# A change to a kernel

A Trainium2 kernel in raw Bass. Each change is traced through the code before it is run; then its result is given, and at the end why.

## The inputs

From the reference program:

~~~python
kernel_name = 'mk_adj_resnorm_d4_adj_r2_0e10b4'
~~~

The reference program's inputs, by name, type and shape:

~~~text
x: float32 [32, 256, 256]
adj: int32 [256, 256]
L0_gnn_W: float32 [256, 512]
L0_gnn_b: float32 [256]
L1_gnn_Wq: float32 [256, 256]
L1_gnn_bq: float32 [256]
L1_gnn_Wk: float32 [256, 256]
L1_gnn_bk: float32 [256]
L1_gnn_Wv: float32 [256, 256]
L1_gnn_bv: float32 [256]
L1_gnn_Wo: float32 [256, 256]
L1_gnn_bo: float32 [256]
L2_gnn_W: float32 [256, 256]
L2_gnn_a_src: float32 [256]
L2_gnn_a_dst: float32 [256]
L3_gnn_Wq: float32 [256, 256]
L3_gnn_bq: float32 [256]
L3_gnn_Wk: float32 [256, 256]
L3_gnn_bk: float32 [256]
L3_gnn_Wv: float32 [256, 256]
L3_gnn_bv: float32 [256]
L3_gnn_Wo: float32 [256, 256]
L3_gnn_bo: float32 [256]
~~~

## The kernel

This version passes the check below. Parts that the changes do not touch are left out, as marked.

~~~python
import concourse.bass as bass
from concourse import mybir
from contextlib import ExitStack
F32 = mybir.dt.float32
F32R = mybir.dt.float32r
I32 = mybir.dt.int32
ACT = mybir.ActivationFunctionType
ALU = mybir.AluOpType
AX = mybir.AxisListType
P = 128
B, N, D = 32, 256, 256
NT = N // P
DT = D // P
H = 8
DH = D // H
# ... lines 16 to 21 left out
WE = D + 2
HIGH, LOW = 0, 1
class Graph:
    def __init__(self, t, par):
        self.t, self.par = t, par
# ... lines 27 to 29 left out
    def has(self, n):
        return not isinstance(self.t, int) or 0 <= 2 * self.t + self.par + n < B
    def is_number(self, n):
        return isinstance(self.t, int) and 2 * self.t + self.par == n
    def count(self, k=1, c=0):
        return self.t * (2 * k) + (self.par * k + c)
    def turns(self, k=1, c=0):
        return self.t * k + c
def wait(eng, sem, value):
    if not isinstance(value, int) or value > 0:
        eng.wait_ge(sem, value)
HEAD = 6
def run_layers(eng, steps, opening, start, opened_after):
    for L, step in enumerate(steps):
# ... lines 44 to 49 left out
        with eng.Fori(0, (B - HEAD - 2) // 2) as t:
            step(Graph(t + HEAD // 2, 0))
            step(Graph(t + HEAD // 2, 1))
        for n in range(B - 2, B + 4):
# ... lines 54 to 58 left out
OPENED_AFTER = {(0, B - 1): [-2], (0, B): [-1], (1, B): [-2, -1], (2, B - 1): [-2], (2, B): [-1]}
TRANSFERS_OPENED_AFTER = {**OPENED_AFTER, (2, B): [], (2, B + 1): [-1]}
def graph_layers_kernel(nc, x, adj, L0_W, L0_b, L1_Wq, L1_bq, L1_Wk, L1_bk, L1_Wv, L1_bv, L1_Wo, L1_bo,
                        L2_W, L2_a_src, L2_a_dst,
                        L3_Wq, L3_bq, L3_Wk, L3_bk, L3_Wv, L3_bv, L3_Wo, L3_bo, out):
    ctx = ExitStack()
    with ctx:
        def sb(name, shape, dt=F32):
            return ctx.enter_context(nc.sbuf_tensor(name, shape, dt))
        def sem(name):
            return ctx.enter_context(nc.semaphore(name))
        x_res = sb("x_res", [P, B, NT * D])
        ident = sb("ident", [P, P])
        mask = sb("mask", [P, NT, N])
        row_any = sb("row_any", [P, NT])
        defined = sb("defined", [P, NT])
        deg = sb("deg", [P, NT])
# ... lines 76 to 82 stand in the diff
        bias_o = {L: sb(f"bias_o{L}", [P, D]) for L in (1, 3)}
        x_in = sb("x_in", [P, 2, NT * D])
        xt = [sb(f"xt_{p}", [P, DT, N], F32R) for p in "hl"]
        q_parts = sb("q_parts", [P, 2, DT, N], F32R)
        k_mixed = [sb(f"k_mixed{i}", [P, 2, DT, N], F32R) for i in range(2)]
        k_low_sb = sb("k_low_sb", [P, DT, N], F32R)
        qz = [sb(f"qz{i}", [P, HG, 2, DT, N], F32R) for i in range(2)]
        v_sb = sb("v_sb", [P, 2, NT, D])
        probs = sb("probs", [P, 4, NT, N])
        probs_t = sb("probs_t", [P, 4, NT * N])
        maxes = sb("maxes", [P, 2, NT])
        neg_max = sb("neg_max", [P, 2, 2 * H])
        sums = sb("sums", [P, 2, 2 * H])
        recip = sb("recip", [P, 2 * H])
        recip_rep = sb("recip_rep", [P, NT, D])
        recip_t = sb("recip_t", [P, DT, N])
        o_t = sb("o_t", [P, DT, N])
        o_parts = [sb(f"o_t_{p}", [P, DT, N], F32R) for p in "hl"]
# ... lines 101 to 107 stand in the diff
        stats = sb("stats", [P, NT, 6])
        mean_var = sb("mean_var", [P, NT, 2])
        var_eps = sb("var_eps", [P, NT])
        rstd = sb("rstd", [P, NT])
        minus_half = sb("minus_half", [P, NT])
        adj_t = [o_parts[p][:] for p in (HIGH, LOW)]
        mj_high, mj_low = k_mixed[1], q_parts
        deg_b = o_t
        y_pair = probs_t[:, 2:4, :].rearrange("p a (t d) -> p a t d", t=NT)
        ps = ctx.enter_context(nc.psum_tensor("ps", [P, 8, 512], F32))
        BANK_X, BANK_O, BANK_PROJ, BANK_S, BANK_PT = 0, 1, 2, 4, 6
        raw_names = ["0i", "0j", "1q", "1k", "1v", "1o", "3q", "3k", "3v", "3o"]
        raw_src = {"0i": L0_W[:, 0:D], "0j": L0_W[:, D:2 * D], "1q": L1_Wq, "1k": L1_Wk, "1v": L1_Wv,
                   "1o": L1_Wo, "3q": L3_Wq, "3k": L3_Wk, "3v": L3_Wv, "3o": L3_Wo}
        raw = {n: x_res[:, i, :].rearrange("p (t d) -> p t d", t=DT) for i, n in enumerate(raw_names)}
        raw2 = x_res[:, 10, :].rearrange("p (t d) -> p t d", t=DT)
# ... lines 124 to 128 left out
        va = x_res[:, 19, 0:4]
        bv_rep = {L: [xt[p][:, :, 0:P] if L == 1 else xt[p][:, :, P:2 * P] for p in (0, 1)]
# ... lines 131 to 157 left out
        def start_of_layer(eng, L):
            if L == 0:
                eng.wait_ge(prepared, 2)
            else:
                eng.wait_ge(layer_done[L - 1][0], 16 * (B // 2))
                eng.wait_ge(layer_done[L - 1][1], 16 * (B // 2))
        def part(eng):
            eng.sem_inc(apart, 1)
        def three_pass(pe_out, pairs):
            n = len(pairs) * 3
            i = 0
            for st, mv in pairs:
                for a, b in ((HIGH, HIGH), (HIGH, LOW), (LOW, HIGH)):
                    last = nc.tensor.matmul(pe_out, st[a], mv[b], start=(i == 0), stop=(i == n - 1))
                    i += 1
            return last
        N_RAW = len(raw_names)
        def prep_sync(sp):
            sp.dma_start(raw["0i"], raw_src["0i"].rearrange("(t p) d -> p t d", p=P)).then_inc(loaded("0i")[0], 16)
            sp.dma_start(adj_i, adj.rearrange("(t p) d -> p t d", p=P)).then_inc(adj_loaded, 16)
            for n in raw_names[1:]:
                sp.dma_start(raw[n], raw_src[n].rearrange("(t p) d -> p t d", p=P)).then_inc(loaded(n)[0], 16)
            sp.dma_start(raw2, L2_W.rearrange("(t p) d -> p t d", p=P)).then_inc(weight_loaded["2"], 16)
            for n, src in row_src.items():
                sp.dma_start(rows[n], src.partition_broadcast(P)).then_inc(rows_loaded, 16)
            for dst, src in ((bias_q[1], L1_bq), (bias_k[1], L1_bk), (bias_v[1], L1_bv),
                             (bias_q[3], L3_bq), (bias_k[3], L3_bk), (bias_v[3], L3_bv)):
                sp.dma_start(dst[:], src.rearrange("(t p) -> p t", p=P), allow_slow_non_contiguous=True).then_inc(rows_loaded, 16)
        columns = [(bv_rep[L][HIGH][:, dt, :], bv_rep[L][LOW][:, dt, :], bias_v[L][:, dt:dt + 1], P)
# ... lines 187 to 194 stand in the diff
            nc.gpsimd.affine_select(out=ident[:], in_=ident[:], compare_op=ALU.not_equal, fill=1.0, base=0,
                                    pattern=[[-1, P]], channel_multiplier=1).then_inc(ident_ready, 1)
            nc.gpsimd.memset(zeros, 0.0).then_inc(consts_ready, 1)
            nc.gpsimd.memset(minus_half[:], -0.5).then_inc(consts_ready, 1)
            for i in range(2):
                nc.gpsimd.memset(qz[i][:].bitcast(F32).rearrange("p a b c d -> p (a b c d)"), 0.0).then_inc(qz_zeroed, 1)
            for i, (high, low, col, n) in enumerate(columns):
                pool.wait_ge(column_high, i + 1)
                nc.gpsimd.tensor_scalar(low, high.bitcast(F32), col, -1.0, ALU.subtract, ALU.mult
                                        ).then_inc(column_low, 1)
            pool.wait_ge(column_low, len(columns))
            pool.sem_inc(prepared, 1)
            pool.wait_ge(prepared, 2)
        def prep_tensor(pe):
            pe.wait_ge(ident_ready, 2)
            for i, n in enumerate(raw_names):
                pe.wait_ge(*loaded(n))
                wait(pe, wt_low, i - 3)
                for dt in range(DT):
                    for ot in range(DT):
                        last = nc.tensor.transpose(ps[:, i % 4, dt * D + ot * P:dt * D + (ot + 1) * P],
                                                   raw[n][:, ot, dt * P:(dt + 1) * P], ident[:])
                last.then_inc(wt_transposed, 1)
            pe.wait_ge(prep_step, 1)
            for jt in range(NT):
                for it in range(NT):
                    last = nc.tensor.transpose(ps[:, 4, jt * N + it * P:jt * N + (it + 1) * P],
                                               adj_f[:, it, jt * P:(jt + 1) * P], ident[:])
# ... lines 223 to 225 left out
            for L in (1, 3):
                last = three_pass(ps[:, 5 + L // 2, 0:D],
                                  [([bv_rep[L][p][:, ct, :] for p in (0, 1)],
                                    [wt[(L, "o")][p][:, ct, :] for p in (0, 1)]) for ct in range(DT)])
            last.then_inc(bias_product, 1)
        def prep_scalar(act):
            for i, n in enumerate(raw_names):
                act.wait_ge(wt_transposed, i + 1)
                nc.scalar.activation(weight_dst(n, HIGH), ps[:, i % 4, :].rearrange("p (t d) -> p t d", t=DT),
                                     ACT.Copy).then_inc(wt_high, 1)
            act.wait_ge(consts_ready, 2)
            act.wait_ge(rows_loaded, 16 * 11)
            for i, (high, low, col, n) in enumerate(columns):
                if i == N_BV:
                    act.wait_ge(va_ready, 1)
                nc.scalar.activation(high, zeros[:, 0:n], ACT.Identity, bias=col).then_inc(column_high, 1)
        def prep_vector(dve):
# ... lines 243 to 249 left out
            for i, n in enumerate(raw_names):
                dve.wait_ge(wt_high, i + 1)
                nc.vector.tensor_tensor(weight_dst(n, LOW), ps[:, i % 4, :].rearrange("p (t d) -> p t d", t=DT),
                                        weight_dst(n, HIGH).bitcast(F32), ALU.subtract).then_inc(wt_low, 1)
            link(nc.vector.reduce_sum(deg[:], adj_f, AX.X))
            link(nc.vector.tensor_scalar(mask[:], adj_f, 0.0, MASKED, ALU.is_equal, ALU.mult))
            link(nc.vector.reduce_max(row_any[:], mask[:], AX.X))
# ... lines 257 to 260 left out
            link(nc.vector.tensor_copy(adj_t[HIGH].rearrange("p t n -> p (t n)"), ps[:, 4, :]))
            link(nc.vector.tensor_tensor(adj_t[LOW].rearrange("p t n -> p (t n)"), ps[:, 4, :],
                                         adj_t[HIGH].bitcast(F32).rearrange("p t n -> p (t n)"), ALU.subtract))
# ... lines 264 to 267 left out
            for i, row in enumerate(("asrc", "adst")):
                for dt in range(DT):
                    link(nc.vector.tensor_tensor_reduce(scratch, raw2[:, dt, :], rows[row], 1.0, 0.0,
                                                        ALU.mult, ALU.add, va[:, 2 * i + dt:2 * i + dt + 1]))
            dve.sem_inc(va_ready, 1)
            link(nc.vector.tensor_copy(w2[HIGH][:, :, 0:D], raw2))
            link(nc.vector.tensor_tensor(w2[LOW][:, :, 0:D], raw2, w2[HIGH][:, :, 0:D].bitcast(F32), ALU.subtract))
            dve.wait_ge(bias_product, 1)
            link(nc.vector.tensor_tensor(bias_o[1][:], ps[:, 5, 0:D], rows["bo1"], ALU.add))
            nc.vector.tensor_tensor(bias_o[3][:], ps[:, 6, 0:D], rows["bo3"], ALU.add).then_inc(prepared, 1)
        class Layer:
            def __init__(self, L, names):
                self.L = L
                if L != 2:
                    names = names + ["residual_ready"]
                shared = ["xt_ps", "xt_high", "xt_low", "y_ps", "y_summed", "y_stats", "y_var",
                          "var_eps_ready", "rstd_ready", "out_ready"]
                self.s = {n: sem(f"L{L}_{n}") for n in shared + names}
                self.x_loaded = [sem(f"L{L}_x_loaded{p}") for p in range(2)]
                self.stored = layer_done[L]
# ... lines 288 to 308 left out
            def pe_transpose_x(self, pe, g):
                pe.wait_ge(self.x_loaded[g.par], g.turns(16, 16))
                wait(pe, self.s["xt_low"], g.count())
                for dt in range(DT):
                    for nt in range(NT):
                        last = nc.tensor.transpose(
                            ps[:, BANK_X, dt * N + nt * P:dt * N + (nt + 1) * P],
                            x_in[:, g.par, nt * D + dt * P:nt * D + (dt + 1) * P], ident[:])
                last.then_inc(self.s["xt_ps"], 1)
            def act_xt_high(self, act, g, xt_used):
                act.wait_ge(self.s["xt_ps"], g.count(1, 1))
                wait(act, xt_used, g.count(1, 0 if self.L in (1, 3) else -1))
                nc.scalar.activation(self.xt(g)[HIGH].rearrange("p t n -> p (t n)"), ps[:, BANK_X, :], ACT.Copy
                                     ).then_inc(self.s["xt_high"], 1)
            def dve_xt_low(self, dve, g):
                dve.wait_ge(self.s["xt_high"], g.count(1, 1))
                nc.vector.tensor_tensor(self.xt(g)[LOW].rearrange("p t n -> p (t n)"), ps[:, BANK_X, :],
                                        self.xt(g)[HIGH].bitcast(F32).rearrange("p t n -> p (t n)"),
                                        ALU.subtract).then_inc(self.s["xt_low"], 1)
            def xt(self, g):
                if self.L in (1, 3) or g.par == 0:
                    return [xt[HIGH][:], xt[LOW][:]]
                return [k_mixed[0][:, HIGH], k_mixed[0][:, LOW]]
            def y(self, g):
                return y_pair[:, g.par] if self.L in (0, 2) else y_sb
            def dve_stats(self, dve, g):
                dve.wait_ge(self.s["y_summed"], g.count(1, 1))
# ... lines 336 to 346 left out
            def pool_rstd(self, pool, g):
                pool.wait_ge(self.s["y_var"], g.count(1, 1))
                part(pool)
                nc.gpsimd.tensor_scalar(var_eps[:], mean_var[:, :, 1], EPS, 1.0, ALU.add, ALU.mult
# ... lines 351 to 370 left out
            def act_normalize(self, act, g):
                act.wait_ge(self.s["shift_ready"], g.count(1, 1))
                wait(act, self.stored[g.par], g.turns(16))
                for nt in range(NT):
                    last = nc.scalar.activation(y_out[:, g.par, nt * D:(nt + 1) * D], self.y(g)[:, nt, :],
                                                ACT.Identity, bias=shift[:, nt:nt + 1], scale=rstd[:, nt:nt + 1])
                last.then_inc(self.s["out_ready"], 1)
            def x_of(self, g, tiles=slice(0, NT)):
                return x_res[:, bass.ds(g.count(), 1), tiles.start * D:tiles.stop * D].rearrange("p a n -> p (a n)")
            def pool_residual(self, pool, g, const):
                pool.wait_ge(self.x_loaded[g.par], g.turns(16, 16))
                part(pool)
                for nt in range(NT):
                    s = slice(nt * D, (nt + 1) * D)
                    last = nc.gpsimd.tensor_tensor(self.x_of(g, slice(nt, nt + 1)), x_in[:, g.par, s], const[nt],
                                                   ALU.add)
                last.then_inc(self.s["residual_ready"], 1)
        class MessagePassing(Layer):
            def __init__(self, L):
                super().__init__(L, ["m_ps", "mj_high_ready", "mj_low_ready", "mi_scaled",
                                     "neg_mean_ready", "shift_ready"])
# ... lines 392 to 406 left out
            def tensor(self, pe):
                S = self.s
                def products(g):
                    pe.wait_ge(S["xt_high"], g.count(1, 1))
                    pe.wait_ge(S["xt_low"], g.count(1, 1))
                    wait(pe, S["mi_scaled"], g.count(1, -1))
                    for nt in range(NT):
                        last = three_pass(ps[:, 2 + 2 * g.par + nt, :],
                                          [([self.xt(g)[p][:, kt, nt * P:(nt + 1) * P] for p in (0, 1)],
                                            [w0[p][:, kt, :] for p in (0, 1)]) for kt in range(DT)])
                    last.then_inc(S["m_ps"], 1)
                def mix(g):
                    pe.wait_ge(S["mj_low_ready"], g.count(1, 1))
                    wait(pe, S["y_summed"], g.count(1, -1))
                    mj = [mj_high[:, g.par], mj_low[:, g.par]]
                    for it in range(NT):
                        last = three_pass(ps[:, 6 + g.par, it * D:(it + 1) * D],
# ... lines 424 to 434 left out
            def scalar(self, act):
                S = self.s
                def step(g):
# ... lines 438 to 441 left out
                    if g.has(0):
                        act.wait_ge(S["m_ps"], g.count(1, 1))
                        wait(act, S["y_ps"], g.count(1, -1))
                        nc.scalar.activation(mj_high[:, g.par],
                                             ps[:, 2 + 2 * g.par:4 + 2 * g.par, D:2 * D], ACT.Copy
                                             ).then_inc(S["mj_high_ready"], 1)
                return step
            def vector(self, dve):
# ... lines 450 to 454 left out
                def scale_mi(g):
                    dve.wait_ge(S["residual_ready"], g.count(1, 1))
                    for nt in range(NT):
                        last = nc.vector.scalar_tensor_tensor(
                            out=probs[:, g.par, nt, :], in0=ps[:, 2 + 2 * g.par + nt, 0:D],
                            scalar=deg[:, nt:nt + 1], in1=self.x_of(g, slice(nt, nt + 1)),
                            op0=ALU.mult, op1=ALU.add)
                    last.then_inc(S["mi_scaled"], 1)
                def y_sum(g):
# ... lines 464 to 466 left out
                    nc.vector.tensor_tensor(self.y(g).rearrange("p t d -> p (t d)"), ps[:, 6 + g.par, :],
                                            probs[:, g.par, :, :].rearrange("p t d -> p (t d)"), ALU.add
                                            ).then_inc(S["y_summed"], 1)
# ... lines 470 to 479 left out
        class Attention(Layer):
            def __init__(self, L):
                super().__init__(L, ["q_ps", "k_ps", "v_ps", "q_high", "q_low", "k_high", "k_copied", "k_low", "v_ready",
                                     "scores_ps", "max_ready", "exp_ready",
                                     "pt_ps",
                                     "pt_even", "pt_odd",
                                     "pv_done",
                                     "recip_ready", "recip_rep_ready", "recip_t_ps", "recip_t_ready",
                                     "o_ready", "o_high", "o_low"])
                self.qz_ready = [sem(f"L{L}_qz_ready{p}") for p in range(2)]
                self.k_mixed_ready = [sem(f"L{L}_k_mixed_ready{p}") for p in range(2)]
            def sync(self, sp):
                S = self.s
                def spread_q(g):
                    if g.is_number(0):
# ... lines 495 to 497 left out
                    wait(sp, S["scores_ps"], g.count(H, -H))
                    for a in range(HG):
                        rows_a = slice(a * DH, (a + 1) * DH)
                        beside = slice((a ^ 1) * DH, ((a ^ 1) + 1) * DH)
# ... lines 502 to 504 left out
                        sp.dma_start(qz[g.par][beside, a, HIGH].bitcast(F32).rearrange("p t n -> p (t n)"),
                                     q_parts[rows_a, HIGH].bitcast(F32).rearrange("p t n -> p (t n)")
                                     ).then_inc(self.qz_ready[g.par], 16)
                def mix_k(g):
                    sp.wait_ge(S["k_low"], g.count(1, 1))
                    sp.wait_ge(S["k_copied"], g.count(1, 1))
                    for a in range(HG):
                        rows_a = slice(a * DH, (a + 1) * DH)
                        beside = slice((a ^ 1) * DH, ((a ^ 1) + 1) * DH)
# ... lines 514 to 516 left out
                def step(g):
                    if g.is_number(-2):
                        self.load(sp, g + 2)
                        self.load(sp, g + 3)
                    elif g.has(2) and not g.is_number(-1):
# ... lines 522 to 543 left out
            def tensor(self, pe):
                S = self.s
                W = {n: wt[(self.L, n)] for n in "qkvo"}
                def project_t(w, bank):
                    for ot in range(DT):
                        last = three_pass(ps[:, bank, ot * N:(ot + 1) * N],
                                          [([w[p][:, kt, ot * P:(ot + 1) * P] for p in (0, 1)],
                                            [xt[p][:, kt, :] for p in (0, 1)]) for kt in range(DT)])
                    return last
                def q(g):
                    pe.wait_ge(S["xt_high"], g.count(1, 1))
                    pe.wait_ge(S["xt_low"], g.count(1, 1))
                    wait(pe, S["v_ready"], g.count())
                    project_t(W["q"], BANK_PROJ).then_inc(S["q_ps"], 1)
                def k(g):
                    wait(pe, S["y_summed"], g.count(1, -2))
                    project_t(W["k"], BANK_PROJ + 1).then_inc(S["k_ps"], 1)
                def v(g, nt):
                    if nt == 0:
                        pe.wait_ge(S["q_low"], g.count(1, 1))
                    last = three_pass(ps[:, BANK_PROJ, nt * D:(nt + 1) * D],
                                      [([xt[p][:, kt, nt * P:(nt + 1) * P] for p in (0, 1)],
                                        [W["v"][p][:, kt, :] for p in (0, 1)]) for kt in range(DT)])
                    if nt == NT - 1:
                        last.then_inc(S["v_ps"], 1)
                def scores(g, h):
# ... lines 570 to 573 left out
                    wait(pe, S["max_ready"], g.count(H, h - 1))
                    for qt in range(NT):
                        for i in range(2):
                            last = nc.tensor.matmul(ps[:, BANK_S + h % 2, qt * N:(qt + 1) * N],
# ... lines 578 to 580 left out
                def transpose_probs(g, h):
                    pe.wait_ge(S["exp_ready"], g.count(H, h + 1))
                    wait(pe, S["pt_odd" if h % 2 else "pt_even"], g.count(H // 2, h // 2))
                    for kt in range(NT):
                        for qt in range(NT):
                            last = nc.tensor.transpose(
                                ps[:, BANK_PT + h % 2, kt * N + qt * P:kt * N + (qt + 1) * P],
                                probs[:, h % 4, qt, kt * P:(kt + 1) * P], ident[:])
                    last.then_inc(S["pt_ps"], 1)
                def pv(g, ot):
# ... lines 591 to 593 left out
                    pe.wait_ge(S["pt_even"], g.count(H // 2, 2 * ot + 2))
                    pe.wait_ge(S["pt_odd"], g.count(H // 2, 2 * ot + 2))
                    for kt in range(NT):
                        for a in range(HG):
                            h = ot * HG + a
                            last = nc.tensor.matmul(ps[a * DH:(a + 1) * DH, BANK_O, ot * N:(ot + 1) * N],
                                                    v_sb[:, g.par, kt, h * DH:(h + 1) * DH],
                                                    probs_t[:, h % 4, kt * N:(kt + 1) * N],
                                                    start=(kt == 0), stop=(kt == NT - 1))
                    last.then_inc(S["pv_done"], 1)
                def transpose_recip(g):
                    pe.wait_ge(S["recip_rep_ready"], g.count(1, 1))
                    wait(pe, S["recip_t_ready"], g.count())
                    if g.has(2):
                        pe.wait_ge(S["xt_low"], g.count(1, 3))
                    for ot in range(DT):
                        for qt in range(NT):
                            last = nc.tensor.transpose(
                                ps[:, BANK_X, ot * N + qt * P:ot * N + (qt + 1) * P],
                                recip_rep[:, qt, ot * P:(ot + 1) * P], ident[:])
                    last.then_inc(S["recip_t_ps"], 1)
                def project_out(g):
                    pe.wait_ge(S["o_high"], g.count(1, 1))
                    pe.wait_ge(S["o_low"], g.count(1, 1))
                    wait(pe, S["y_summed"], g.count())
                    if g.has(2):
                        pe.wait_ge(S["k_low"], g.count(1, 3))
                    for nt in range(NT):
                        last = three_pass(ps[:, BANK_PROJ + 1, nt * D:(nt + 1) * D],
                                          [([o_parts[p][:, ot, nt * P:(nt + 1) * P] for p in (0, 1)],
                                            [W["o"][p][:, ot, :] for p in (0, 1)]) for ot in range(DT)])
                    last.then_inc(S["y_ps"], 1)
                def step(g):
                    now, after, before = g.has(0), g.has(1), g.has(-1)
                    for h in range(H):
# ... lines 629 to 639 left out
                        if h < 2 and before:
                            transpose_probs(g + -1, H - 2 + h)
# ... lines 642 to 652 left out
            def scalar(self, act):
                S = self.s
                def biased(dst, bank, bias, done):
                    for ot in range(DT):
                        last = nc.scalar.activation(dst[:, ot, :], ps[:, bank, ot * N:(ot + 1) * N],
                                                    ACT.Identity, bias=bias[:, ot:ot + 1])
                    last.then_inc(done, 1)
                def q_high(g):
# ... lines 661 to 663 left out
                    biased(q_parts[:, HIGH], BANK_PROJ, bias_q[self.L], S["q_high"])
                def k_high(g):
                    act.wait_ge(S["k_ps"], g.count(1, 1))
                    biased(k_mixed[g.par][:, 0], BANK_PROJ + 1, bias_k[self.L], S["k_high"])
                def v_copy(g):
                    act.wait_ge(S["v_ps"], g.count(1, 1))
                    nc.scalar.activation(v_sb[:, g.par, :, :],
                                         ps[:, BANK_PROJ, :].rearrange("p (t d) -> p t d", t=NT), ACT.Copy
                                         ).then_inc(S["v_ready"], 1)
                def exps(g, h):
                    act.wait_ge(S["max_ready"], g.count(H, h + 1))
                    for qt in range(NT):
                        j = NT * h + qt
                        last = nc.scalar.activation(probs[:, h % 4, qt, :], probs[:, h % 4, qt, :], ACT.Exp,
                                                    bias=neg_max[:, g.par, j:j + 1], scale=-1.0,
                                                    accum_out=sums[:, g.par, j:j + 1])
                    last.then_inc(S["exp_ready"], 1)
                def pt_odd(g, h):
                    act.wait_ge(S["pt_ps"], g.count(H, h + 1))
                    wait(act, S["pv_done"], g.count(2, h // HG))
                    nc.scalar.activation(probs_t[:, h % 4, :], ps[:, BANK_PT + 1, :], ACT.Copy
                                         ).then_inc(S["pt_odd"], 1)
                def recip_t_copy(g):
                    act.wait_ge(S["recip_t_ps"], g.count(1, 1))
                    wait(act, S["o_ready"], g.count())
                    nc.scalar.activation(recip_t[:].rearrange("p t n -> p (t n)"), ps[:, BANK_X, :], ACT.Copy
                                         ).then_inc(S["recip_t_ready"], 1)
                def o_high(g):
                    act.wait_ge(S["o_ready"], g.count(1, 1))
                    wait(act, S["y_ps"], g.count())
                    nc.scalar.activation(o_parts[HIGH][:], o_t[:], ACT.Copy).then_inc(S["o_high"], 1)
                def step(g):
                    now, after, before = g.has(0), g.has(1), g.has(-1)
                    for h in range(H):
                        if h == 0 and before:
                            exps(g + -1, H - 1)
# ... lines 700 to 703 left out
                        if h == 1 and before:
                            pt_odd(g + -1, H - 1)
# ... lines 706 to 720 left out
            def vector(self, dve):
                S = self.s
                def biased_low(low, bank, bias, high, done):
                    for ot in range(DT):
                        last = nc.vector.scalar_tensor_tensor(
                            out=low[:, ot, :], in0=ps[:, bank, ot * N:(ot + 1) * N],
                            scalar=bias[:, ot:ot + 1], in1=high[:, ot, :].bitcast(F32),
                            op0=ALU.add, op1=ALU.subtract)
                    last.then_inc(done, 1)
                def q_low(g):
                    dve.wait_ge(S["q_high"], g.count(1, 1))
                    biased_low(q_parts[:, LOW], BANK_PROJ, bias_q[self.L], q_parts[:, HIGH], S["q_low"])
                def k_low(g):
# ... lines 734 to 736 left out
                    biased_low(k_low_sb, BANK_PROJ + 1, bias_k[self.L], k_mixed[g.par][:, 0], S["k_low"])
                def masked_max(g, h):
                    dve.wait_ge(S["scores_ps"], g.count(H, h + 1))
                    wait(dve, S["pt_ps"], g.count(H, h - 3))
                    part(dve)
                    for qt in range(NT):
                        j = NT * h + qt
                        last = nc.vector.tensor_tensor_reduce(
                            probs[:, h % 4, qt, :], ps[:, BANK_S + h % 2, qt * N:(qt + 1) * N],
                            mask[:, qt, :], -SCALE, HIGHEST, ALU.add, ALU.min, neg_max[:, g.par, j:j + 1])
                    last.then_inc(S["max_ready"], 1)
                def pt_even(g, h):
                    dve.wait_ge(S["pt_ps"], g.count(H, h + 1))
                    wait(dve, S["pv_done"], g.count(2, h // HG))
                    nc.vector.tensor_copy(probs_t[:, h % 4, :], ps[:, BANK_PT, :]).then_inc(S["pt_even"], 1)
                def recip_sums(g):
                    dve.wait_ge(S["exp_ready"], g.count(H, H))
# ... lines 754 to 757 left out
                    for qt in range(NT):
                        last = nc.vector.tensor_scalar(recip_rep[:, qt].rearrange("p (h d) -> p h d", h=H),
                                                       r[:, :, qt:qt + 1].to_broadcast([P, H, DH]),
                                                       defined[:, qt:qt + 1], None, ALU.mult)
                    last.then_inc(S["recip_rep_ready"], 1)
                def normalize_o(g):
# ... lines 764 to 766 left out
                    nc.vector.tensor_tensor(o_t[:].rearrange("p t n -> p (t n)"), ps[:, BANK_O, :],
                                            recip_t[:].rearrange("p t n -> p (t n)"), ALU.mult
                                            ).then_inc(S["o_ready"], 1)
                def o_low(g):
                    dve.wait_ge(S["o_high"], g.count(1, 1))
                    nc.vector.tensor_tensor(o_parts[LOW][:].rearrange("p t n -> p (t n)"),
                                            o_t[:].rearrange("p t n -> p (t n)"),
                                            o_parts[HIGH][:].bitcast(F32).rearrange("p t n -> p (t n)"),
                                            ALU.subtract).then_inc(S["o_low"], 1)
                def y_sum(g):
# ... lines 777 to 779 left out
                    nc.vector.tensor_tensor(y_sb[:].rearrange("p t d -> p (t d)"), ps[:, BANK_PROJ + 1, :],
                                            self.x_of(g), ALU.add).then_inc(S["y_summed"], 1)
                def step(g):
                    now, after, before = g.has(0), g.has(1), g.has(-1)
                    for h in range(H):
                        if now:
                            masked_max(g, h)
                        if h == 0 and before:
                            pt_even(g + -1, H - 2)
# ... lines 789 to 793 left out
                            recip_sums(g + -1)
                        if h == 1 and after:
                            q_low(g + 1)
                        if h == 3 and after:
                            k_low(g + 1)
                        if h == 3 and g.has(-2):
                            self.dve_stats(dve, g + -2)
                        if h == 4 and before:
                            normalize_o(g + -1)
                        if h == 5 and before:
                            o_low(g + -1)
                        if h == 6 and g.has(2):
                            self.dve_xt_low(dve, g + 2)
                        if h == 7 and g.has(-2):
                            self.dve_normalize(dve, g + -2)
# ... lines 809 to 815 stand in the diff
            def sync(self, sp):
                def step(g):
                    if g.has(2):
                        self.load(sp, g + 2)
                    if g.has(-4):
                        self.store(sp, g + -4)
                return step
            def gpsimd(self, pool):
                def step(g):
                    if g.has(-2):
                        self.pool_rstd(pool, g + -2)
                        self.pool_shift(pool, g + -2)
                return step
# ... lines 829 to 843 stand in the diff
                                          [([self.xt(g)[p][:, kt, nt * P:(nt + 1) * P] for p in (0, 1)],
                                            [w2[p][:, kt, :] for p in (0, 1)]) for kt in range(DT)])
                    last.then_inc(S["wh_ps"], 1)
                def transpose_probs(g):
                    pe.wait_ge(S["exp_ready"], g.count(1, 1))
                    wait(pe, S["pt_ready"], g.count())
                    for mt in range(NT):
                        for nt in range(NT):
                            last = nc.tensor.transpose(ps[:, 4, mt * N + nt * P:mt * N + (nt + 1) * P],
                                                       probs[:, 2 + g.par, nt, mt * P:(mt + 1) * P], ident[:])
                    last.then_inc(S["pt_ps"], 1)
                def weighted_sum(g):
                    pe.wait_ge(S["pt_ready"], g.count(1, 1))
                    pe.wait_ge(S["wh_ready"], g.count(1, 1))
                    wait(pe, S["y_summed"], g.count(1, -1))
                    for nt in range(NT):
                        for mt in range(NT):
                            last = nc.tensor.matmul(ps[:, 6 + g.par, nt * D:(nt + 1) * D],
                                                    probs_t[:, 0, mt * N + nt * P:mt * N + (nt + 1) * P],
                                                    v_sb[:, g.par, mt, :], start=(mt == 0), stop=(mt == NT - 1))
                    last.then_inc(S["y_ps"], 1)
                def step(g):
                    if g.has(-1):
                        transpose_probs(g + -1)
# ... lines 868 to 877 stand in the diff
                def wh_copy(g):
                    act.wait_ge(S["wh_ps"], g.count(1, 1))
# ... lines 880 to 897 stand in the diff
                    act.wait_ge(S["neg_max_ready"], g.count(1, 1))
                    wait(act, S["recip_raw"], g.count(1, -1))
                    for nt in range(NT):
                        last = nc.scalar.activation(probs[:, 2 + g.par, nt, :], probs[:, 2 + g.par, nt, :],
                                                    ACT.Exp, bias=node_max[:, 2, nt:nt + 1],
                                                    accum_out=sums[:, g.par, nt:nt + 1])
                    last.then_inc(S["exp_ready"], 1)
                def step(g):
                    if g.has(0):
                        wh_copy(g)
                    if g.has(2):
# ... lines 909 to 918 stand in the diff
                S = self.s
                def masked_max(g):
                    dve.wait_ge(S["dst_ps"], g.count(1, 1))
                    wait(dve, S["summed"], g.count())
                    part(dve)
                    for nt in range(NT):
                        last = nc.vector.tensor_tensor_reduce(probs[:, 0, nt, :], ps[:, 1, 0:N], mask[:, nt, :],
                                                              1.0, LOWEST, ALU.add, ALU.max,
                                                              maxes[:, g.par, nt:nt + 1])
                    last.then_inc(S["max_ready"], 1)
                def pt_copy(g):
                    dve.wait_ge(S["pt_ps"], g.count(1, 1))
                    wait(dve, S["y_ps"], g.count())
                    nc.vector.tensor_scalar(probs_t[:, 0, :], ps[:, 4, :], 0.0, None, ALU.max
                                            ).then_inc(S["pt_ready"], 1)
                def raw_recip(g):
                    dve.wait_ge(S["exp_ready"], g.count(1, 1))
                    nc.vector.reciprocal(src_recip[:, 0, :], sums[:, g.par, :NT]).then_inc(S["recip_raw"], 1)
                def guarded_recip(g):
                    dve.wait_ge(S["recip_raw"], g.count(1, 1))
                    nc.vector.scalar_tensor_tensor(out=src_recip[:, 1, :], in0=src_recip[:, 0, :], scalar=0.0,
# ... lines 940 to 948 stand in the diff
                    nc.vector.scalar_tensor_tensor(out=node_max[:, 1, :], in0=node_max[:, 0, :], scalar=NEG_SLOPE,
                                                   in1=node_max[:, 0, :], op0=ALU.mult, op1=ALU.max
                                                   ).then_inc(S["row_max"], 1)
                def negated_max(g):
                    dve.wait_ge(S["row_max"], g.count(1, 1))
                    wait(dve, S["exp_ready"], g.count())
                    nc.vector.tensor_scalar(node_max[:, 2, :], node_max[:, 1, :], -1.0, None, ALU.mult
                                            ).then_inc(S["neg_max_ready"], 1)
                def leaky(g):
                    dve.wait_ge(S["summed"], g.count(1, 1))
                    wait(dve, S["pt_ps"], g.count(1, -1))
                    nc.vector.scalar_tensor_tensor(out=probs[:, 2 + g.par].rearrange("p t n -> p (t n)"),
                                                   in0=probs[:, 1].rearrange("p t n -> p (t n)"),
                                                   scalar=NEG_SLOPE,
                                                   in1=probs[:, 1].rearrange("p t n -> p (t n)"),
                                                   op0=ALU.mult, op1=ALU.max).then_inc(S["logits_ready"], 1)
                def y_sum(g):
# ... lines 966 to 968 left out
                    for nt in range(NT):
                        last = nc.vector.scalar_tensor_tensor(
                            out=self.y(g)[:, nt, :], in0=ps[:, 6 + g.par, nt * D:(nt + 1) * D],
                            scalar=src_recip[:, 1, nt:nt + 1], in1=self.x_of(g, slice(nt, nt + 1)),
                            op0=ALU.mult, op1=ALU.add)
                    last.then_inc(S["y_summed"], 1)
# ... lines 975 to 990 left out
                    if g.has(-1):
                        guarded_recip(g + -1)
                    if g.has(-2):
                        self.dve_stats(dve, g + -2)
                return step
        layers = [MessagePassing(0), Attention(1), GraphAttention(2), Attention(3)]
        def opening(eng, L):
            before = layers[L - 1]
            if eng is nc.sync:
                for p in range(2):
                    eng.wait_ge(layer_done[L - 1][p], 16)
                eng.wait_ge(before.s["xt_ps"], B)
                if L - 1 != 2:
                    eng.wait_ge(before.s["residual_ready"], B)
# ... lines 1005 to 1011 stand in the diff
        def _(sp):
            prep_sync(sp)
            run_layers(sp, [layer.sync(sp) for layer in layers], opening, start_of_layer, TRANSFERS_OPENED_AFTER)
            sp.wait_ge(layer_done[3][0], 16 * (B // 2))
            sp.wait_ge(layer_done[3][1], 16 * (B // 2))
        @block.gpsimd
        def _(pool):
            prep_gpsimd(pool)
            run_layers(pool, [layer.gpsimd(pool) for layer in layers], opening, start_of_layer, OPENED_AFTER)
        @block.tensor
        def _(pe):
            prep_tensor(pe)
            run_layers(pe, [layer.tensor(pe) for layer in layers], opening, start_of_layer, OPENED_AFTER)
        @block.scalar
        def _(act):
            prep_scalar(act)
            run_layers(act, [layer.scalar(act) for layer in layers], opening, start_of_layer, OPENED_AFTER)
        @block.vector
        def _(dve):
            prep_vector(dve)
            run_layers(dve, [layer.vector(dve) for layer in layers], opening, start_of_layer, OPENED_AFTER)
# ... lines 1033 to 1035 left out
def kernel(**inputs):
# ... lines 1037 to 1042 left out
    for name in _INS:
        a = _np.ascontiguousarray(inputs[name])
        arrays[f"in_{name}"] = a
        args.append(nc.dram_tensor(f"in_{name}", a.shape, _mybir.dt.from_np(a.dtype), kind="ExternalInput").ap())
    args.append(nc.dram_tensor("out_y", (B, N, D), _mybir.dt.float32, kind="ExternalOutput").ap())
# ... lines 1048 to 1050 left out
~~~

## The check

Each version is built for the chip and then run in the instruction-level simulator with its race detector on. The run must end, and the outputs must be finite and agree with the reference within bounds. A version can fail by a data race, a semaphore race, a deadlock, NaN or inf, wrong values, a read of memory that it has not written, or a refusal by the build. The simulator fills memory that was never written with NaN and refuses most reads of bytes that still belong to an earlier tile.

## Change 1, to the kernel above

~~~diff
--- before.py
+++ after.py
@@ -76,7 +76,6 @@
         w0 = [sb(f"w0_{p}", [P, DT, 2 * D], F32R) for p in "hl"]
         wt = {(L, n): [sb(f"w{L}{n}_{p}", [P, DT, D], F32R) for p in "hl"] for L in (1, 3) for n in "qkvo"}
         w2 = [sb(f"w2_{p}", [P, DT, WE], F32R) for p in "hl"]
-        dst_rep = [sb(f"dst_rep_{p}", [P, DT, P], F32R) for p in "hl"]
         bias_q = {L: sb(f"bias_q{L}", [P, DT]) for L in (1, 3)}
         bias_k = {L: sb(f"bias_k{L}", [P, DT]) for L in (1, 3)}
         bias_v = {L: sb(f"bias_v{L}", [P, DT]) for L in (1, 3)}
@@ -101,7 +100,7 @@
         y_sb = sb("y_sb", [P, NT, D])
         y_out = sb("y_out", [P, 2, NT * D])
         node_max = sb("node_max", [P, 3, NT])
-        e_src = sb("e_src", [P, 2, NT])
+        e_ends = sb("e_ends", [P, 2, NT, 2])
         neg_mean = sb("neg_mean", [P, NT])
         shift = sb("shift", [P, NT])
         src_recip = sb("src_recip", [P, 2, NT])
@@ -187,8 +186,10 @@
                    for L in (1, 3) for dt in range(DT)]
         N_BV = len(columns)
         for dt in range(DT):
-            columns.append((w2[HIGH][:, dt, D:WE], w2[LOW][:, dt, D:WE], va[:, dt:dt + 1], WE - D))
-            columns.append((dst_rep[HIGH][:, dt, :], dst_rep[LOW][:, dt, :], va[:, 2 + dt:3 + dt], P))
+            for end in range(2):
+                column = slice(D + end, D + end + 1)
+                columns.append((w2[HIGH][:, dt, column], w2[LOW][:, dt, column],
+                                va[:, 2 * end + dt:2 * end + dt + 1], 1))
         def prep_gpsimd(pool):
             nc.gpsimd.memset(ident[:], 0.0).then_inc(ident_ready, 1)
             pool.wait_ge(ident_ready, 1)
@@ -809,7 +810,7 @@
                 return step
         class GraphAttention(Layer):
             def __init__(self, L):
-                super().__init__(L, ["dst_ps", "max_ready", "wh_ps", "e_src_ready", "wh_ready", "src_max",
+                super().__init__(L, ["dst_ps", "max_ready", "wh_ps", "e_ends_ready", "wh_ready", "src_max",
                                      "row_max", "neg_max_ready", "summed", "logits_ready", "exp_ready",
                                      "pt_ps", "pt_ready", "recip_raw", "recip_ready",
                                      "neg_mean_ready", "shift_ready"])
@@ -829,15 +830,17 @@
             def tensor(self, pe):
                 S = self.s
                 def dst_rows(g):
-                    pe.wait_ge(S["xt_high"], g.count(1, 1))
-                    pe.wait_ge(S["xt_low"], g.count(1, 1))
+                    pe.wait_ge(S["e_ends_ready"], g.count(1, 1))
                     wait(pe, S["max_ready"], g.count())
-                    three_pass(ps[:, 1, 0:N],
-                               [([dst_rep[p][:, kt, :] for p in (0, 1)], [self.xt(g)[p][:, kt, :] for p in (0, 1)])
-                                for kt in range(DT)]).then_inc(S["dst_ps"], 1)
+                    for mt in range(NT):
+                        last = nc.tensor.transpose(ps[:, 1, mt * P:(mt + 1) * P],
+                                                   e_ends[:, g.par, mt, 1:2].to_broadcast([P, P]), ident[:])
+                    last.then_inc(S["dst_ps"], 1)
                 def wh(g):
                     if g.is_number(0):
                         pe.wait_ge(layers[1].s["y_summed"], B)
+                    pe.wait_ge(S["xt_high"], g.count(1, 1))
+                    pe.wait_ge(S["xt_low"], g.count(1, 1))
                     wait(pe, S["wh_ready"], g.count())
                     for nt in range(NT):
                         last = three_pass(ps[:, 2 + nt, 0:WE],
@@ -868,10 +871,11 @@
                     if g.has(2):
                         self.pe_transpose_x(pe, g + 2)
                     if g.has(1):
-                        dst_rows(g + 1)
                         wh(g + 1)
                     if g.has(-1):
                         weighted_sum(g + -1)
+                    if g.has(1):
+                        dst_rows(g + 1)
                 return step
             def scalar(self, act):
                 S = self.s
@@ -880,18 +884,19 @@
                     wait(act, S["y_ps"], g.count(1, -1))
                     nc.scalar.activation(v_sb[:, g.par, :, :], ps[:, 2:4, 0:D], ACT.Copy
                                          ).then_inc(S["wh_ready"], 1)
-                def e_src_copy(g):
+                def e_ends_copy(g):
                     act.wait_ge(S["wh_ps"], g.count(1, 1))
                     wait(act, S["src_max"], g.count(1, -1))
-                    nc.scalar.activation(e_src[:, g.par, :], ps[:, 2:4, D], ACT.Copy
-                                         ).then_inc(S["e_src_ready"], 1)
+                    wait(act, S["dst_ps"], g.count(1, -1))
+                    nc.scalar.activation(e_ends[:, g.par], ps[:, 2:4, D:WE], ACT.Copy
+                                         ).then_inc(S["e_ends_ready"], 1)
                 def source_sum(g):
-                    act.wait_ge(S["e_src_ready"], g.count(1, 1))
+                    act.wait_ge(S["e_ends_ready"], g.count(1, 1))
                     act.wait_ge(S["max_ready"], g.count(1, 1))
                     wait(act, S["logits_ready"], g.count())
                     for nt in range(NT):
                         last = nc.scalar.activation(probs[:, 1, nt, :], probs[:, 0, nt, :], ACT.Identity,
-                                                    bias=e_src[:, g.par, nt:nt + 1])
+                                                    bias=e_ends[:, g.par, nt, 0:1])
                     last.then_inc(S["summed"], 1)
                 def exps(g):
                     act.wait_ge(S["logits_ready"], g.count(1, 1))
@@ -909,10 +914,11 @@
                         self.act_xt_high(act, g + 2, S["wh_ps"])
                     if g.has(0):
                         exps(g)
+                    if g.has(1):
+                        e_ends_copy(g + 1)
                     if g.has(-3):
                         self.act_normalize(act, g + -3)
                     if g.has(1):
-                        e_src_copy(g + 1)
                         source_sum(g + 1)
                 return step
             def vector(self, dve):
@@ -940,9 +946,9 @@
                                                    in1=row_any[:], op0=ALU.max, op1=ALU.mult
                                                    ).then_inc(S["recip_ready"], 1)
                 def source_max(g):
-                    dve.wait_ge(S["e_src_ready"], g.count(1, 1))
+                    dve.wait_ge(S["e_ends_ready"], g.count(1, 1))
                     dve.wait_ge(S["max_ready"], g.count(1, 1))
-                    nc.vector.tensor_tensor(node_max[:, 0, :], maxes[:, g.par, 0:NT], e_src[:, g.par, :], ALU.add
+                    nc.vector.tensor_tensor(node_max[:, 0, :], maxes[:, g.par, 0:NT], e_ends[:, g.par, :, 0], ALU.add
                                             ).then_inc(S["src_max"], 1)
                 def row_max(g):
                     dve.wait_ge(S["src_max"], g.count(1, 1))
@@ -1005,7 +1011,7 @@
             if eng is nc.tensor:
                 eng.wait_ge(before.s["xt_low"], B)
                 for name in {0: ["mi_scaled"], 1: ["recip_t_ready", "o_ready", "v_ready"],
-                             2: ["wh_ready", "e_src_ready"]}[L - 1]:
+                             2: ["wh_ready", "e_ends_ready"]}[L - 1]:
                     eng.wait_ge(before.s[name], B)
         block = ctx.enter_context(nc.Block())
         @block.sync
~~~

### Trace

1. Hunks in order.
- SBUF: `dst_rep` (two [P, DT, P] tensors) goes, and `e_src` [P, 2, NT] becomes `e_ends` [P, 2, NT, 2].
- `columns`: `w2` column D takes `va[dt]`, and column D+1 takes `va[2+dt]`.
- Semaphore `e_src_ready` is renamed `e_ends_ready`.
- `dst_rows`: six-product matmul groups become two transposes of a broadcast column into bank 1. The xt waits move to `wh`.
- PE step: `dst_rows(g+1)` moves behind `weighted_sum(g-1)`.
- ACT: `e_ends_copy` reads `ps[:, 2:4, D:WE]`, gains a `dst_ps` wait, and moves ahead of `act_normalize`. `source_sum` takes its bias from index 0.
- DVE: `source_max` reads `e_ends[:, g.par, :, 0]`.
- The layer 3 opening waits under the new name.

2. Is space or a count disturbed? SBUF loses 2·2·128·4 = 2048 bytes per partition and gains 16, so no sum is needed. `columns` held 4 + 2·2 = 8 entries and now holds 4 + 2·2 = 8. `N_BV` is still 4, so `va_ready` is still waited for before the first entry that reads `va`. `pool.wait_ge(column_low, len(columns))` follows the list.

3. Are both new columns filled with the right vector? `va[:, 2 * i + dt]` is written with i=0 for `asrc` and i=1 for `adst`. The change reads `va[:, 2 * end + dt]`. For end=0, dt=1 that is va[1], source. For end=1, dt=0 it is va[2], destination. Slices D..D+1 and D+1..D+2 cover all of D:WE = 256:258 for both parts. DVE writes only 0:D. `nc.scalar.activation(high, zeros[:, 0:n], ...)` has n=1 and matches the one-column output. Column D+1 of the product is therefore x·(W a_dst), with both xt parts and both weight parts in `three_pass`. The numbers agree with the former row to rounding.

4. Does the copy have legal shapes? Output `e_ends[:, g.par]` is [128, 2, 2], and input `ps[:, 2:4, D:WE]` is [128, 2, 2], fp32, read by ScalarE from banks 2 and 3. `bias=e_ends[:, g.par, nt, 0:1]` is [128, 1]. The DVE input `[:, g.par, :, 0]` is [128, 2] with step 2, beside `maxes[:, g.par, 0:NT]`, also [128, 2]. All three are ordinary operands.

5. Does the transpose give the intended row? With in[p, c] = e[p] for every c, out[c, p] = e[p]: every partition receives the destination terms along the free axis. For mt=0 it fills columns 0:128 and for mt=1 columns 128:256, as `masked_max` reads at `ps[:, 1, 0:N]`. The source is fp32 in SBUF with partitions in dim 0 and step 0 in the free dim. The Trainium skill puts partitions in dim 0 and lets later dims be element steps, and it names no ban on step 0 for this operand. The second transpose may clear written-bits across bank 1, but bits and not data (the Trainium skill, PSUM page). The first half survives, and nothing accumulates there.

6. Who still waits for xt? `dst_rows` was the first reader. The two waits now stand in `wh(g)` before its matmuls, so graph 0 in step −1 waits for `xt_high` ≥ 1 and `xt_low` ≥ 1. For reuse, `act_xt_high(g+2, S["wh_ps"])` waits `wh_ps` ≥ g+1, meaning `wh(g)`, the only remaining reader of that parity's buffer on PE, has finished.

7. Can `wh(g+1)` overwrite banks 2 and 3 while `e_ends_copy(g)` reads? It waits `wh_ready` ≥ g+1, signalled by `wh_copy(g)` in ACT step g. `e_ends_copy(g)` was issued in ACT step g−1, and ACT is strict FIFO. Numbers: `wh(6)` waits for 6, from `wh_copy(5)` in step 5, while the copy of 5 ran in step 4. The order stays after the move, because the copy only moves within its step.

8. Is `e_ends` reused safely? Copy(g) overwrites the parity of g−2. The readers are:
- `source_max(g-2)`, covered by `src_max` ≥ g−1;
- the PE `dst_rows(g-2)`, covered by `dst_ps` ≥ g−1;
- `source_sum(g-2)`, on ACT in step g−3, covered by `logits_ready` ≥ g−1, for which `exps(g-2)` waits on ACT in step g−2, since `leaky(g-2)` waits for `summed` ≥ g−1.

For g=2 the waits for `src_max` and `dst_ps` ask for 1 each, and for g=31 they ask for 30. PE's read waits `e_ends_ready` ≥ g+1, and so do both other readers.

9. Bank 1: `dst_rows(g)` waits `max_ready` ≥ g, so DVE has read g−1. `masked_max(g)` waits `dst_ps` ≥ g+1. For graph 0, layer 1's bank 1 has been read by `normalize_o`. The layer 2 opening waits `o_ready` ≥ B on PE, so the first write is ordered.

10. Is there a new cycle? The new edge is ACT copy(g+1) → PE `dst_rows(g+1)` → DVE `masked_max(g+1)`. On ACT the copy stands behind `wh_copy(g)`, `act_xt_high(g+2)` and `exps(g)`. On PE the row stands behind `transpose_probs(g-1)`, `pe_transpose_x(g+2)`, `wh(g+1)` and `weighted_sum(g-1)`.
- Step −1: PE transposes x of 1 and runs `wh(0)`. ACT makes xt of 1 and runs copy(0), with no `exps`. PE runs `dst_rows(0)`, DVE finds the max, and ACT sums. This moves.
- Step 0: `exps(0)` needs `logits_ready` ≥ 1 and `neg_max_ready` ≥ 1, both from DVE. Only then come copy(1) and `dst_rows(1)`.
- Step 5: PE also needs `pt_ready` ≥ 5 from `pt_copy(4)` before `dst_rows(6)`. ACT needs `leaky(5)` and `negated_max(5)` before copy(6).
- Step 31: `g.has(1)` is false, so neither move applies.

11. So DVE must issue `leaky(g)`, `negated_max(g)` and `pt_copy(g-1)` before `masked_max(g+1)`. The order of its step is in lines 975 to 990, which are left out. Does a printed line force it otherwise? `masked_max(g+1)` waits `summed` ≥ g+1, and `leaky(g)` waits for the same value. Either could come first; nothing printed puts the max first. `pt_copy(g-1)` depends on `pt_ps` from the first item of PE step g. `weighted_sum(g-1)` also asks `y_summed` ≥ g−2, a graph two further back. No printed line closes a cycle, but this remains the open point.

12. The layer seams: after layer 1's step B, PE runs steps −2 and −1 of layer 2. `wh(0)` waits `layers[1].s["y_summed"]` = B, as before. `dst_rows(0)` adds a wait on ACT's own step −1, which needs only `wh_ps` ≥ 1 and x transposes already issued. ACT has no `has(0)` work there. At layer 3, `e_ends_ready` ≥ 32 comes from ACT step 30, before PE can be held at the opening behind step 31. No `e_src` name survives in the printed lines.

13. Weighing: values, shapes, waits for reuse and bank ordering hold. The riskiest new access is the PE read of `e_ends[:, g.par, mt, 1:2]`, closed by `pe.wait_ge(S["e_ends_ready"], g.count(1, 1))` on one side and `wait(act, S["dst_ps"], g.count(1, -1))` on the other. The leading alternative is a deadlock, should the unseen DVE order put `masked_max(g+1)` ahead of `leaky(g)` or `pt_copy(g-1)`. The printed lines show no such fault, so a pass is the forecast.

Verdict before the run: it passes the check (chance of passing: 70 in 100).

### Result

The version deadlocked.

~~~text
DeadlockException: Deadlock detected!
simulate(): machine quiescent with 6 timeline(s) still parked — deadlock:
  Core 0: PE waits for DVE, DVE waits for PE.
  The program has branches, so an instruction said to be still to come may never run.
  Core 0: PE is stuck at I-3950 (EventSemaphore, just before kernel.py:170): L1_y_summed (Sem151) is 31 and must be >= 32. DVE I-9249 (TensorTensor, kernel.py:781) would add 1, but comes 6 instructions after I-9243, where DVE is stuck.
  Core 0: DVE is stuck at I-9243 (EventSemaphore, just before kernel.py:931): L2_dst_ps (Sem197) is 0 and must be >= 1. PE I-3965 (Matmult, kernel.py:836) would add 1, but comes 14 instructions after I-3950, where PE is stuck; 9 more instructions would add to it.
  Core 0: SP is stuck at I-458 (DMACopy, kernel.py:308): L1_out_ready (Sem156) is 31 and must be >= 32. DVE I-9261 (TensorScalarPtr, kernel.py:361) would add 1, but comes 14 instructions after I-9243, where DVE is stuck.
  Core 0: PL is stuck at I-1239 (EventSemaphore, just before kernel.py:351): L1_y_var (Sem153) is 31 and must be >= 32. DVE I-9257 (BNStatsAggregate, kernel.py:346) would add 1, but comes 11 instructions after I-9243, where DVE is stuck.
  Core 0: ACT is stuck at I-7065 (Activation, kernel.py:891): L2_wh_ps (Sem199) is 0 and must be >= 1. PE I-3962 (Matmult, kernel.py:170) would add 1, but comes 12 instructions after I-3950, where PE is stuck; 9 more instructions would add to it.
~~~

## Trying a fix

PE is held at `wh(0)` of layer 2, where `L1_y_summed` is 31 and must be 32. The missing increment is DVE's layer 1 `y_sum(31)`, six instructions behind `masked_max(0)`, where DVE waits for `dst_ps` ≥ 1. `OPENED_AFTER` runs layer 2's steps -2 and -1 after layer 1's step B; the `y_sum` therefore likely stands in step B + 1. Formerly `dst_rows(0)` came ahead of `wh(0)`. The change moved it behind and made it read the product of `wh(0)`, so the two waits close a cycle. The `y_summed` wait must stay: `wh(0)` writes bank 3, which `y_sum(31)` reads. A repair must put `y_sum(31)` ahead of `masked_max(0)` on DVE. Opening step -1 after step B + 1 on every engine does so and keeps their orders alike. The layer 3 seam has no such pair.

~~~diff
--- before.py
+++ after.py
@@ -57,5 +57,5 @@
                     opening(eng, L + 1)
                 steps[L + 1](Graph(-1, opens + 2))
-OPENED_AFTER = {(0, B - 1): [-2], (0, B): [-1], (1, B): [-2, -1], (2, B - 1): [-2], (2, B): [-1]}
+OPENED_AFTER = {(0, B - 1): [-2], (0, B): [-1], (1, B): [-2], (1, B + 1): [-1], (2, B - 1): [-2], (2, B): [-1]}
 TRANSFERS_OPENED_AFTER = {**OPENED_AFTER, (2, B): [], (2, B + 1): [-1]}
 def graph_layers_kernel(nc, x, adj, L0_W, L0_b, L1_Wq, L1_bq, L1_Wk, L1_bk, L1_Wv, L1_bv, L1_Wo, L1_bo,
~~~

DVE now issues layer 1's `y_sum(31)` before `masked_max(0)`, so PE's wait for 32 can end and `dst_ps` can follow. Layer 1's tail needs nothing from layer 2's step -1, and no reuse wait or space changes. The transfers inherit the entry, and they already use a B + 1 key. The remaining risk is the left-out DVE order: `masked_max(g+1)` ahead of `leaky(g)` or `pt_copy(g-1)` would deadlock from an early step. A pass is more likely. Chance of passing: 72 in 100.

The patched version passed the check.

The run confirms that opening step -1 one step later breaks the cycle, with `y_sum(31)` by step B + 1, which rested on left-out lines. It was not run on a chip. The patch cures the fault and keeps the change, but it puts step -1 behind step B + 1 on every engine, while the cycle names only the order on DVE; moving DVE alone was not tested. "must stay" and "A repair must" say too much: a product written outside bank 3 needs neither.

## Why change 1 failed

The rule: on in-order queues, a producer moved behind a block inherits the waits of that block, and the engine that meets them must not already be held for that producer. It comes from two queues, PE and DVE, each of which issues in program order.

In the passing kernel the same wait was harmless, because `dst_rows(0)` needed only xt and PE issued it before reaching `wh(0)`.

In-order semaphore waits that cannot be met would hang a chip too, a cause that the Trainium skill's page on debugging hangs names; not run there.

The trace in hindsight. Step 12 went wrong. It reached the seam and wrote that `wh(0)` waits for `layers[1].s["y_summed"]` = B, "as before", without asking which DVE instruction supplies the 32nd increment, and then said that the new wait "needs only `wh_ps` ≥ 1".

The printed code hints at where the increment stands. `o_low(g + -1)` runs at `h == 5`, and `project_out` waits for it, so `y_sum` of that graph cannot come early in the same step. Every call from `recip_sums` to the end of layer 1's DVE step is printed without `y_sum`, while `dve_stats(dve, g + -2)` at `h == 3` needs it. The call itself is left out; at a low `h` it would serve g−2. The message shows it behind layer 2's step −1, and the passing run shows that it comes no later than step B+1.

Step 10 called step −1 moving for the same reason, and step 13 let the waits hold and kept only the steady loop as the alternative. Step 11 looked for the deadlock in the steady loop, over `leaky` and `pt_copy`; the message shows none of those pairs. The patched version leaves the loop's order as it was and ran to the end.

To carry over. When a producer is moved behind another block on an in-order queue, list every wait in that block, one-time `is_number(0)` waits included. In the loop and at each overlapped layer seam, check that the engine supplying them is not already held, directly or through another engine, for the moved producer.
